# A change to a kernel

A Trainium2 kernel in raw Bass. Each change is traced through the code before it is run; then its result is given, and at the end why.

## The inputs

The reference program's inputs, by name, type and shape:

~~~text
x: float32 [1, 1024, 128]
cond_1024: float32 [1, 128]
ctx_1024: float32 [1, 6404, 128]
L0_xcond_q_mu: float32 [1, 1, 128]
L0_xcond_q_logsig: float32 [1, 1, 128]
L0_xcond_lnkv_g: float32 [128]
L0_xcond_lnkv_b: float32 [128]
L0_xcond_lnq_g: float32 [128]
L0_xcond_lnq_b: float32 [128]
L0_xcond_lnm_g: float32 [128]
L0_xcond_lnm_b: float32 [128]
L0_xcond_lnp_g: float32 [128]
L0_xcond_lnp_b: float32 [128]
L0_xcond_wk: float32 [128, 128]
L0_xcond_bk: float32 [128]
L0_xcond_wv: float32 [128, 128]
L0_xcond_bv: float32 [128]
L0_xcond_wq: float32 [128, 128]
L0_xcond_bq: float32 [128]
L0_xcond_wu: float32 [128, 128]
L0_xcond_bu: float32 [128]
L0_xcond_w1: float32 [128, 128]
L0_xcond_b1: float32 [128]
L0_xcond_w2: float32 [128, 128]
L0_xcond_b2: float32 [128]
L0_ffn_ln1_w: float32 [128]
L0_ffn_ln1_b: float32 [128]
L0_ffn_q_w: float32 [128, 128]
L0_ffn_q_b: float32 [128]
L0_ffn_k_w: float32 [128, 128]
L0_ffn_k_b: float32 [128]
L0_ffn_v_w: float32 [128, 128]
L0_ffn_v_b: float32 [128]
L0_ffn_o_w: float32 [128, 128]
L0_ffn_o_b: float32 [128]
L0_ffn_ln2_w: float32 [128]
L0_ffn_ln2_b: float32 [128]
L0_ffn_router_w: float32 [128, 16]
L0_ffn_fc1_w: float32 [16, 128, 512]
L0_ffn_fc1_b: float32 [16, 512]
L0_ffn_fc2_w: float32 [16, 512, 128]
L0_ffn_fc2_b: float32 [16, 128]
L1_xcond_ln1_w: float32 [128]
L1_xcond_ln1_b: float32 [128]
L1_xcond_ln2_w: float32 [128]
L1_xcond_ln2_b: float32 [128]
L1_xcond_Wq: float32 [1024, 128]
L1_xcond_Wkv: float32 [2048, 128]
L1_xcond_Wo: float32 [128, 1024]
L1_ffn_rW1: float32 [128, 256]
L1_ffn_rb1: float32 [256]
L1_ffn_rW2: float32 [256, 4]
L1_ffn_rb2: float32 [4]
L1_ffn_We1: float32 [4, 128, 512]
L1_ffn_be1: float32 [4, 512]
L1_ffn_We2: float32 [4, 512, 128]
L1_ffn_be2: float32 [4, 128]
~~~

## The kernel

This version passes the check below. Parts that the changes do not touch are left out, as marked.

~~~python
import concourse.bass as bass
from concourse import mybir
from contextlib import ExitStack
F32 = mybir.dt.float32
F32R = mybir.dt.float32r
BF16 = mybir.dt.bfloat16
U32 = mybir.dt.uint32
ALU = mybir.AluOpType
ACT = mybir.ActivationFunctionType
AX = mybir.AxisListType.X
ds = bass.ds
P = 128
D = 128
TOKENS = 1024
TT = TOKENS // P
# ... lines 16 to 26 left out
GROUP = 4
NG = H0 // GROUP
# ... lines 29 to 67 left out
class Core:
    def __init__(self, nc, ctx):
        self.nc, self.ctx, self.signals, self.names = nc, ctx, {}, 0
        self.ps = ctx.enter_context(nc.psum_tensor("banks", [P, 8, 512], F32))
# ... lines 72 to 87 left out
def load_constants(k, A):
    loaded, made = k.sig("constants_loaded"), k.sig("constants_made")
    with k.nc.Block() as block:
# ... lines 91 to 98 left out
        def _(pool):
            pool.memset(k.ident[:], 0.0).then_inc(made.sem, 1)
# ... lines 101 to 103 left out
            pool.affine_select(out=k.ident[:], in_=k.ident[:], compare_op=ALU.not_equal, fill=1.0, base=0,
# ... lines 105 to 108 left out
def layernorm_rows(k, src, dst, gain=None, shift=None):
    step, rooted = k.sig("norm_step"), k.sig("norm_rooted")
    over = [P, TT, D]
    with k.nc.Block() as block:
        @block.vector
        def _(v):
# ... lines 115 to 126 left out
            if gain is not None:
                step.link(v, v.tensor_tensor(dst, dst, shift.unsqueeze(1).to_broadcast(over), ALU.add))
# ... lines 129 to 135 left out
def transpose_rows(k, src, dst, gain=None, shift=None):
    turned, kept = k.sig("turned"), k.sig("turned_kept")
    with k.nc.Block() as block:
        @block.tensor
        def _(pe):
            for t in range(TT):
                pe.transpose(k.ps[:, t // 4, t % 4 * P:(t % 4 + 1) * P], src[:, t, :],
                             k.ident[:]).then_inc(turned.sem, 1)
        @block.vector
        def _(v):
            v.wait_ge(turned.sem, turned.at(4))
            if gain is None:
                v.tensor_copy(dst[:, 0:512], k.ps[:, 0, :]).then_inc(kept.sem, 1)
            else:
                v.tensor_scalar(dst[:, 0:512], k.ps[:, 0, :], gain, shift, ALU.mult, ALU.add).then_inc(kept.sem, 1)
        @block.scalar
        def _(act):
            act.wait_ge(turned.sem, turned.at(TT))
            if gain is None:
                act.activation(dst[:, 512:1024], k.ps[:, 1, :], ACT.Copy).then_inc(kept.sem, 1)
            else:
                act.activation(dst[:, 512:1024], k.ps[:, 1, :], ACT.Identity, bias=shift,
                               scale=gain).then_inc(kept.sem, 1)
    turned.total += TT
    kept.total += 2
# ... lines 161 to 193 left out
def load_context(k, A, rows, rest):
# ... lines 195 to 197 left out
    with k.nc.Block() as block:
# ... lines 199 to 205 left out
        def _(v):
            def shift(n):
                _, parts, a, tiles = pieces[n]
                v.wait_ge(rooted.sem, rooted.at(n + 1))
                v.scalar_tensor_tensor(out=k.shift[0:parts, a:a + tiles], in0=k.moments[0:parts, a:a + tiles, 0],
                                       scalar=-1.0, in1=k.stat[0:parts, 2, a:a + tiles], op0=ALU.mult,
                                       op1=ALU.mult).then_inc(shifted.sem, 1)
            for n, (piece, parts, a, tiles) in enumerate(pieces):
# ... lines 214 to 222 left out
                if n:
                    shift(n - 1)
            shift(len(pieces) - 1)
# ... lines 226 to 232 left out
        def _(act):
            for n, (piece, parts, a, tiles) in enumerate(pieces):
                act.wait_ge(shifted.sem, shifted.at(n + 1))
                for t in range(tiles):
                    last = act.activation(piece[:, t, :], piece[:, t, :], ACT.Identity,
                                          bias=k.shift[0:parts, a + t:a + t + 1],
# ... lines 239 to 243 left out
def slot_keys_values(k, rows, rest, k_high, k_low, values):
# ... lines 245 to 250 left out
    with ExitStack() as ctx:
        staged = k.sb("staged_rows", [P, 2, PREP, D], ctx=ctx)
        inputs = k.sb("slot_inputs", [P, 2, W], ctx=ctx)
        turned = k.ps[:, 0:2, :].rearrange("p b c -> p (b c)")
# ... lines 255 to 258 left out
        with nc.Block() as block:
# ... lines 260 to 263 left out
            def stage_and_keep(act, i, r, tiles, parts):
# ... lines 265 to 271 left out
                act.activation(k.zT[:, ds(at, width(tiles, parts))], turned[:, 0:width(tiles, parts)],
# ... lines 273 to 282 left out
            def turn(pe, i, r, tiles, parts):
# ... lines 284 to 287 left out
                for t in range(tiles):
                    last = pe.transpose(turned[:, t * P:t * P + parts], staged[0:parts, r, t, :],
                                        k.ident[0:parts, 0:parts])
# ... lines 291 to 305 left out
            def take_input(v, i, r, tiles, parts):
# ... lines 307 to 309 left out
                v.tensor_scalar(inputs[:, r, 0:width(tiles, parts)], turned[:, 0:width(tiles, parts)],
# ... lines 311 to 531 left out
def slot_attention(k, A, whole=True):
    with ExitStack() as ctx:
# ... lines 534 to 545 left out
        turned = k.sb("slots_turned", [P, TOKENS], ctx=ctx)
# ... lines 547 to 566 left out
        def take_queries(v, half, bank):
            cols = slice(half * 512, (half + 1) * 512)
            split_columns(k, v, bank, k.col("L0_xcond_bq"), 1.0, turned[:, cols], q_high[:, cols], q_low[:, cols])
# ... lines 570 to 581 left out
        for _ in range(ITERATIONS):
# ... lines 583 to 586 left out
            slot_normalise(k, total, vsum, turned, inverse)
            project_rows(k, turned, k.square("L0_xcond_wu"), take_update)
            layernorm_rows(k, slots[:], normed[:])
            transpose_rows(k, normed, turned, k.col("L0_xcond_lnm_g"), k.col("L0_xcond_lnm_b"))
            gelu_columns(k, k.square("L0_xcond_w1"), turned, k.col("L0_xcond_b1"), total,
                         add_to_slots("L0_xcond_b2", "cond_1024"))
            project_rows(k, total, k.square("L0_xcond_w2"), take_sum)
            layernorm_rows(k, normed[:], slots[:], gain=k.row("L0_xcond_lnp_g"), shift=k.row("L0_xcond_lnp_b"))
# ... lines 595 to 598 left out
def causal_attention(k, xaT, values, context, sent):
    nc = k.nc
    parts = nc.dram_tensor("query_key_parts", [4, P, TOKENS], F32, kind="Internal").ap()
    S = {name: k.sig("causal_" + name) for name in (
        "parted", "loaded_even", "loaded_odd", "cleared", "fill", "peak", "peaked", "negated", "turned", "shift", "score", "expd",
        "added", "kept", "back", "inverted", "context", "grouped")}
    LOADED, LOADS = ("loaded_even", "loaded_odd"), 6 * 16
    def inc(name, instruction):
        instruction.then_inc(S[name].sem, 1)
    def wait(engine, name, n):
        if n > 0:
            engine.wait_ge(S[name].sem, S[name].at(n))
    zeroed, keys_cleared = k.sig("experts_zeroed"), k.sig("causal_keys_cleared")
    with ExitStack() as ctx:
        zeros = k.sb("expert_zeros", [P, E0 * CAP * D // P], ctx=ctx)
        queries = [k.sb("queries", [P, GROUP, TOKENS], F32R, ctx=ctx) for _ in range(2)]
        keys = [k.sb("keys", [P, GROUP, TOKENS], F32R, ctx=ctx) for _ in range(2)]
        with ExitStack() as inner:
            whole = k.sb("split_whole", [P, TOKENS], ctx=inner)
            split = k.sb("split_parts", [P, 4, TOKENS], F32R, ctx=inner)
            for n, (w, b, scale) in enumerate((("L0_ffn_q_w", "L0_ffn_q_b", float(HD0) ** -0.5),
                                               ("L0_ffn_k_w", "L0_ffn_k_b", 1.0))):
                def take(v, half, bank):
                    cols = slice(half * 512, (half + 1) * 512)
                    split_columns(k, v, bank, k.col(b), scale, whole[:, cols], split[:, 2 * n, cols],
                                  split[:, 2 * n + 1, cols])
                project_columns(k, k.square(w), xaT, take)
            with nc.Block() as block:
                @block.sync
                def _(sp):
                    sp.dma_start(parts.rearrange("n p t -> p n t"), split[:].bitcast(F32)).then_inc(S["parted"].sem, 16)
                    sp.wait_ge(S["parted"].sem, 16)
                @block.gpsimd
                def _(pool):
                    for tile in keys:
                        pool.memset(tile[:].bitcast(F32), 0.0).then_inc(keys_cleared.sem, 1)
                    pool.wait_ge(keys_cleared.sem, 2)
                    for tile in keys:
                        pool.memset(tile[64:65].bitcast(F32), 1.0).then_inc(keys_cleared.sem, 1)
                    pool.wait_ge(keys_cleared.sem, 4)
                @block.vector
                def _(v):
                    inc("cleared", v.memset(zeros[:], 0.0))
                    for tile in queries:
                        inc("cleared", v.memset(tile[:].bitcast(F32), 0.0))
                    wait(v, "cleared", 3)
            S["cleared"].total += 3
        probs = k.sb("causal_probs", [P, 2, GROUP, TOKENS], ctx=ctx)
        value = k.sb("causal_value", [P, TT, 2, GROUP * 32], ctx=ctx)
        peaks = k.sb("causal_peaks", [P, GROUP, 64 + TT], ctx=ctx)
        out_sb = k.sb("causal_out", [P, TOKENS], ctx=ctx)
        inverse = k.sb("causal_inverse", [P, TT, GROUP], ctx=ctx)
        mask = k.sb("causal_mask", [P, 2, P], BF16, ctx=ctx)
        ident = k.sb("identity_short", [P, P], BF16, ctx=ctx)
        whole_mask = k.sb("whole_mask", [P, 2, P], ctx=ctx)
        piece_peaks = k.sb("causal_piece_peaks", [P, GROUP, TT, 2], ctx=ctx)
        spread = k.ps[:, 0:4, :]
        turned = k.ps[:, 4:6, :]
        out = k.ps[:, 6:8, :]
        with nc.Block() as block:
            @block.gpsimd
            def _(pool):
                pool.memset(whole_mask[:], 0.0).then_inc(S["cleared"].sem, 1)
                wait(pool, "cleared", 1)
                for n, sign in enumerate((1, -1)):
                    pool.affine_select(out=whole_mask[:, n, :], in_=whole_mask[:, n, :], compare_op=ALU.is_ge,
                                       fill=NEG, base=0, pattern=[[-sign, P]],
                                       channel_multiplier=sign).then_inc(S["cleared"].sem, 1)
                wait(pool, "cleared", 3)
                pool.tensor_copy(mask[:], whole_mask[:]).then_inc(S["cleared"].sem, 1)
                pool.tensor_copy(ident[:], k.ident[:]).then_inc(S["cleared"].sem, 1)
                pool.memset(peaks[:], 0.0).then_inc(S["cleared"].sem, 1)
                pool.memset(piece_peaks[:], NEG).then_inc(S["cleared"].sem, 1)
                wait(pool, "cleared", 7)
        S["cleared"].total += 7
        def pieces(a, b):
            return [(x, min(b, (x // 512 + 1) * 512)) for x in [a] + [c for c in (512,) if a < c < b]]
        for_peaks = [(h, t, a, b) for h in range(GROUP) for t in range(TT) for a, b in pieces(0, (t + 1) * P)]
        for_probs = [(j, h, a, b) for j in range(TT) for h in range(GROUP) for a, b in pieces(0, TOKENS - j * P)]
        NP = len(for_peaks)
# ... lines 679 to 685 stand in the diff
            for tile, order in ((queries[r], (0, 1, 0)), (keys[r], (2, 2, 3))):
                for n, part in enumerate(order):
                    sp.dma_start(tile[n * HD0:(n + 1) * HD0].bitcast(F32), parts[part, g * 32:(g + 1) * 32, :]
                                 .rearrange("(h r) t -> r h t", r=HD0)) \
                      .then_inc(S[LOADED[r]].sem, 16)
        def fill(pe, g, n):
            h, t, a, b = for_peaks[n]
            r = g % 2
            if n == 0:
                wait(pe, LOADED[r], LOADS * (g // 2 + 1))
            wait(pe, "peak", NP * g + n - 1)
            diagonal = b == (t + 1) * P
            last = pe.matmul(spread[:, n % 2, 0:b - a], queries[r][:, h, t * P:(t + 1) * P], keys[r][:, h, a:b],
                             start=True, stop=not diagonal)
            if diagonal:
                last = pe.matmul(spread[:, n % 2, b - a - P:b - a], ident[:], mask[:, 0, :], start=False, stop=True)
            inc("fill", last)
        def turn_peaks(pe, g, h):
            wait(pe, "negated", GROUP * g + h + 1)
            if h:
                wait(pe, "shift", GROUP * g + h)
            else:
                wait(pe, "context", g - 1)
            for t in range(TT):
                last = pe.transpose(turned[0:65, t // 4, t % 4 * P:(t % 4 + 1) * P], peaks[:, h, t:t + 65], k.ident[:])
            inc("turned", last)
        def score(pe, g, n):
            j, h, a, b = for_probs[n]
            r = g % 2
            if n == 0:
                wait(pe, "shift", GROUP * (g + 1))
            wait(pe, "expd", NP * g + n - 1)
            last = pe.matmul(spread[:, 2 + n % 2, 0:b - a], keys[r][:, h, j * P:(j + 1) * P],
                             queries[r][:, h, j * P + a:j * P + b], start=True, stop=a > 0)
            if a == 0:
                last = pe.matmul(spread[:, 2 + n % 2, 0:P], ident[:], mask[:, 1, :], start=False, stop=True)
            inc("score", last)
        def add(pe, g, j):
            wait(pe, "expd", NP * g + until[j + 1])
            if j == 0:
                wait(pe, "kept", g)
                wait(pe, "grouped", g + 1)
            for a, b in pieces(j * P, TOKENS):
                for h in range(GROUP):
                    last = pe.matmul(out[32 * h:32 * h + 32, a // 512, a % 512:(b - 1) % 512 + 1],
                                     value[:, j, g % 2, 32 * h:32 * h + 32], probs[:, j % 2, h, a - j * P:b - j * P],
                                     start=j == 0, stop=j == (3 if a < 512 else TT - 1))
            inc("added", last)
        def tensor_group(pe, g):
            after = None if g == NG - 1 else 0 if g is None else g + 1
            behind = 0 if g is None else BEHIND
# ... lines 737 to 744 stand in the diff
                    if m > PER_HEAD and m % PER_HEAD == 3:
                        turn_peaks(pe, after, m // PER_HEAD - 1)
            if g is not None:
# ... lines 748 to 762 stand in the diff
                                        turned[64:65], ACT.Copy))
        def scalar_group(act, g):
            after = None if g == NG - 1 else 0 if g is None else g + 1
            behind = 0 if g is None else BEHIND
            for n in range(NP + behind):
                if g is not None and n < NP:
                    j, h, a, b = for_probs[n]
                    wait(act, "score", NP * g + n + 1)
                    if h == 0 and a == 0:
                        wait(act, "added", TT * g + max(j - 1, 0))
                    inc("expd", act.activation(probs[:, j % 2, h, a:b], spread[:, 2 + n % 2, 0:b - a], ACT.Exp))
                m = n - behind - 2
                if after is not None and m > PER_HEAD and m % PER_HEAD == 3:
                    shift(act, after, m // PER_HEAD - 1)
            if after is not None:
                shift(act, after, GROUP - 1)
            if g is not None:
                wait(act, "added", TT * (g + 1))
                wait(act, "back", g)
                inc("kept", act.activation(out_sb[:].rearrange("p (b c) -> p b c", b=2), out, ACT.Copy))
        def vector_group(v, g):
            after = None if g == NG - 1 else 0 if g is None else g + 1
            if after is not None:
                for n, (h, t, a, b) in enumerate(for_peaks):
                    wait(v, "fill", NP * after + n + 1)
                    inc("peak", v.reduce_max(piece_peaks[:, h, t, a // 512:a // 512 + 1], spread[:, n % 2, 0:b - a],
                                             axis=AX))
                    if b == TOKENS:
                        wait(v, "peak", NP * after + n + 1)
                        wait(v, "turned", GROUP * after)
                        inc("peaked", v.reduce_max(peaks[:, h, 64:64 + TT], piece_peaks[:, h], axis=AX))
                        wait(v, "peaked", GROUP * after + h + 1)
                        inc("negated", v.tensor_scalar(peaks[:, h, 64:64 + TT], peaks[:, h, 64:64 + TT], -1.0, None,
                                                       ALU.mult))
            if g is not None:
                wait(v, "back", g + 1)
                rows = turned.rearrange("p b (t h c) -> p (b t) h c", t=4, h=GROUP)
                inc("inverted", v.reciprocal(inverse[:], rows[:, :, :, HD0]))
                wait(v, "inverted", g + 1)
                inc("context", v.tensor_tensor(
                    context[:, :, g * GROUP * HD0:(g + 1) * GROUP * HD0].rearrange("p t (h c) -> p t h c", h=GROUP),
                    rows[:, :, :, 0:HD0], inverse[:].unsqueeze(3).to_broadcast([P, TT, GROUP, HD0]), ALU.mult))
        def pool_group(pool, g):
            if g is not None:
                wait(pool, "added", TT * (g - 1))
                inc("grouped", pool.tensor_copy(value[:, :, g % 2, :], values[:, :, g * GROUP * 32:(g + 1) * GROUP * 32]))
        def groups(engine, part):
            for g in (None,) + tuple(range(NG)):
                part(engine, g)
        with nc.Block() as block:
            @block.sync
            def _(sp):
                load(sp, 0)
                sp.dma_start(sent[0:E0 * CAP, :].rearrange("(p r) d -> p (r d)", p=P), zeros[:]).then_inc(zeroed.sem, 16)
                for g in range(1, NG):
                    load(sp, g)
                sp.wait_ge(zeroed.sem, 16)
            @block.tensor
            def _(pe):
                groups(pe, tensor_group)
            @block.scalar
            def _(act):
                groups(act, scalar_group)
            @block.vector
            def _(v):
                groups(v, vector_group)
            @block.gpsimd
            def _(pool):
                groups(pool, pool_group)
def route(k, xt, xtT, router, weights, scatter, gather):
    nc = k.nc
    with ExitStack() as ctx:
        sb = lambda name, shape, dtype=F32: k.sb(name, shape, dtype, ctx=ctx)
        logits = sb("logits", [P, TT, E0])
        best = sb("best", [P, TT, 8])
        place = sb("best_place", [P, TT, 8], U32)
        placef = sb("best_placef", [P, TT, 2])
        probs = sb("router_probs", [P, TT, E0])
        total = sb("router_total", [P, TT, 1])
        chosen = sb("chosen", [P, TT, 2 * E0])
        before = sb("chosen_before", [P, TT + 1, 2 * E0])
        location = sb("location", [P, TT, 2 * E0])
        product = sb("route_product", [P, TT, 2 * E0])
        kept = sb("kept", [P, TT, 2])
# ... lines 847 to 901 left out
        with nc.Block() as block:
# ... lines 903 to 909 left out
            def _(v):
# ... lines 911 to 920 left out
                keep(k, v, v.reduce_sum(kept[:], both(chosen), axis=AX))
# ... lines 922 to 932 left out
                keep(k, v, v.tensor_tensor(slot[:], slot[:], kept[:], ALU.mult))
                keep(k, v, v.tensor_copy(gather[:], slot[:]))
                keep(k, v, v.tensor_scalar(kept[:], kept[:], -1.0, 1.0, ALU.mult, ALU.add))
                keep(k, v, v.tensor_tensor(spare[:], spare[:], kept[:], ALU.mult))
# ... lines 937 to 939 left out
def sixteen_experts(k, A, xt, weights, scatter, gather, sent, back):
# ... lines 941 to 943 left out
    S = {name: k.sig("expert_" + name) for name in (
        "sent", "rows", "biases", "bias_scaled", "turned", "input", "up", "gelu", "down", "scaled", "stored", "back")}
    LOADED = [k.sig(f"expert_loaded_{r}") for r in range(RING)]
    with ExitStack() as ctx:
# ... lines 948 to 988 left out
        def turn_rows(pe):
            pe.wait_ge(S["rows"].sem, 16 * E0)
            for e in range(E0):
                pe.transpose(k.ps[:, e // 4, e % 4 * P:(e % 4 + 1) * P], rows[:, e, :], k.ident[:]) \
                  .then_inc(S["turned"].sem, 1)
            pe.wait_ge(S["input"].sem, S["input"].at(4))
        def keep_turned(copy, engine, banks):
            for b in banks:
                engine.wait_ge(S["turned"].sem, S["turned"].at(4 * b + 4))
# ... lines 998 to 1033 left out
        with nc.Block() as block:
# ... lines 1035 to 1056 left out
            def _(pool):
# ... lines 1058 to 1063 left out
                for t in range(TT):
                    for n in range(2):
                        pool.indirect_dma_start(
                            out=back[:, t, n, :], out_offset=None, in_=got,
                            in_offset=bass.IndirectOffsetOnAxis(ap=gather[:, t, n:n + 1], axis=0)) \
                            .then_inc(S["back"].sem, 16)
                pool.wait_ge(S["back"].sem, 2 * TT * 16)
def causal_layer(k, A):
    with ExitStack() as outer:
# ... lines 1073 to 1075 left out
        turned = k.sb("hidden_turned", [P, TOKENS], ctx=outer)
        layernorm_rows(k, k.x[:], hidden[:])
        layernorm_rows(k, hidden[:], normed[:])
        transpose_rows(k, normed, turned, k.col("L0_ffn_ln1_w"), k.col("L0_ffn_ln1_b"))
        with ExitStack() as ctx:
            values = k.sb("values_by_head", [P, TT, H0 * 32], ctx=ctx)
            context = k.sb("attention_context", [P, TT, D], ctx=ctx)
# ... lines 1083 to 1092 left out
            project_rows(k, turned, k.square("L0_ffn_v_w"), take_values)
            causal_attention(k, turned, values, context, sent)
            transpose_rows(k, context, turned)
# ... lines 1096 to 1098 left out
        project_rows(k, turned, k.square("L0_ffn_o_w"), take_output)
        layernorm_rows(k, hidden[:], normed[:], gain=k.row("L0_ffn_ln2_w"), shift=k.row("L0_ffn_ln2_b"))
        transpose_rows(k, normed, turned)
        with ExitStack() as ctx:
# ... lines 1103 to 1106 left out
            back = k.sb("experts_back", [P, TT, 2, D], ctx=ctx)
# ... lines 1108 to 1113 left out
            route(k, normed, turned, router, weights, scatter, gather)
            sixteen_experts(k, A, normed, weights, scatter, gather, sent, back)
            with k.nc.Block() as block:
                @block.vector
                def _(v):
                    over = [P, TT, D]
                    keep(k, v, v.tensor_tensor(k.x[:], k.x[:], hidden[:], ALU.add))
                    for n in range(2):
                        keep(k, v, v.tensor_tensor(normed[:], back[:, :, n, :],
                                                   weights[:, :, n:n + 1].to_broadcast(over), ALU.mult))
                        keep(k, v, v.tensor_tensor(k.x[:], k.x[:], normed[:], ALU.add))
def dense_experts(k, A):
# ... lines 1126 to 1128 left out
    with ExitStack() as ctx:
# ... lines 1130 to 1210 left out
        with nc.Block() as block:
            @block.tensor
            def _(pe):
                for t in range(TT):
                    pe.transpose(k.ps[0:E1, t // 4, t % 4 * P:(t % 4 + 1) * P], probs[:, t, :],
                                 k.ident[:]).then_inc(S["down"].sem, 1)
# ... lines 1217 to 1288 left out
def perceiver_attention(k, A, rows):
# ... lines 1290 to 1298 left out
    with ExitStack() as ctx:
# ... lines 1300 to 1346 left out
        def inc(name, instruction, n=1):
            instruction.then_inc(S[name].sem, n)
        def wait(engine, name, value):
            if not isinstance(value, int) or value > 0:
                engine.wait_ge(S[name].sem, value)
# ... lines 1352 to 1555 left out
        def tensor_between(pe, pair, h, hp, g, gp, after, weights):
# ... lines 1557 to 1562 left out
            if g is not None:
                wait(pe, "peaked", S["peaked"].at(2) + g * 2)
                for t in range(TT):
                    last = pe.transpose(fills[0:65, t // 4, t % 4 * P:(t % 4 + 1) * P], peak[:, t:t + 65], k.ident[:])
                inc("shifted", last)
            if after:
# ... lines 1569 to 1590 left out
        def scalar_between(act, next_pair, h, hp, g, gp, after):
# ... lines 1592 to 1602 left out
            if after:
                scalar_queries(act, g + 1, hp_of(gp))
        def vector_between(v, h, hp, g, gp, after):
# ... lines 1606 to 1621 left out
            if after:
# ... lines 1623 to 1663 left out
        with nc.Block() as block:
            @block.sync
            def _(sp):
                def part(sp, pair, h, hp, g, gp, after, before):
# ... lines 1668 to 1679 left out
                    if after:
# ... lines 1681 to 1686 left out
            def _(pool):
                def part(pool, pair, h, hp, g, gp, after, before):
# ... lines 1689 to 1701 left out
            def _(pe):
                def part(pe, pair, h, hp, g, gp, after, before):
# ... lines 1704 to 1710 left out
                    tensor_between(pe, pair, h, hp, g, gp, after, weights)
# ... lines 1712 to 1716 left out
            def _(act):
                def part(act, pair, h, hp, g, gp, after, before):
# ... lines 1719 to 1721 left out
                    scalar_between(act, 0 if h is None else pair + 1, h, hp, g, gp, after)
                run(act, part)
            @block.vector
            def _(v):
                def part(v, pair, h, hp, g, gp, after, before):
# ... lines 1727 to 1729 left out
                    vector_between(v, h, hp, g, gp, after)
# ... lines 1731 to 1738 left out
def build(nc, A, out, stages=(1, 2, 3, 4)):
    with ExitStack() as ctx:
# ... lines 1741 to 1744 left out
        k.ident = k.sb("identity", [P, P])
# ... lines 1746 to 1750 left out
        k.shift = k.sb("row_shift", [P, CT + 1])
# ... lines 1752 to 1808 left out
~~~

## The check

Each version is built for the chip and then run in the instruction-level simulator with its race detector on. The run must end, and the outputs must be finite and agree with the reference within bounds. A version can fail by a data race, a semaphore race, a deadlock, NaN or inf, wrong values, a read of memory that it has not written, or a refusal by the build. The simulator fills memory that was never written with NaN and refuses most reads of bytes that still belong to an earlier tile.

## Change 1, to the kernel above

~~~diff
--- before.py
+++ after.py
@@ -679,7 +679,7 @@
         assert len(for_probs) == NP
         PER_HEAD = NP // GROUP
         until = [sum(piece[0] < j for piece in for_probs) for j in range(TT + 1)]
-        BEHIND = 8
+        BEHIND = 2
         def load(sp, g):
             r = g % 2
             wait(sp, "score", NP * (g - 1))
@@ -737,8 +737,10 @@
             for n in range(NP + behind):
                 if g is not None and n < NP:
                     score(pe, g, n)
-                if g is not None and n + 1 in [u + 4 for u in until[1:TT]]:
+                if g is not None and n + 1 - 4 in until[1:TT]:
                     add(pe, g, until.index(n + 1 - 4) - 1)
+                if g and n == 5:
+                    turn_back(pe, g - 1)
                 m = n - behind
                 if after is not None and m >= 0:
                     fill(pe, after, m)
@@ -748,15 +750,16 @@
                 add(pe, g, TT - 1)
             if after is not None:
                 turn_peaks(pe, after, GROUP - 1)
-            if g is not None:
-                wait(pe, "kept", g + 1)
-                if after is not None:
-                    wait(pe, "shift", GROUP * (after + 1))
-                wait(pe, "context", g)
-                for t in range(TT):
-                    last = pe.transpose(turned[:, t // 4, t % 4 * P:(t % 4 + 1) * P], out_sb[:, t * P:(t + 1) * P],
-                                        k.ident[:])
-                inc("back", last)
+            if g is not None and after is None:
+                turn_back(pe, g)
+        def turn_back(pe, g):
+            wait(pe, "kept", g + 1)
+            wait(pe, "shift", GROUP * min(g + 2, NG))
+            wait(pe, "context", g)
+            for t in range(TT):
+                last = pe.transpose(turned[:, t // 4, t % 4 * P:(t % 4 + 1) * P], out_sb[:, t * P:(t + 1) * P],
+                                    k.ident[:])
+            inc("back", last)
         def shift(act, g, h):
             wait(act, "turned", GROUP * g + h + 1)
             inc("shift", act.activation(queries[g % 2][64:65, h, :].rearrange("p (b c) -> p b c", b=2),
~~~

### Trace

1. Hunks, in order.
 - `BEHIND = 8` becomes 2: the lag of `fill` on the tensor queue (`m = n - behind`) and of `shift` on the scalar queue (`m = n - behind - 2`); spread banks 0 to 3 and semaphores fill, peak, turned, shift.
 - The `add` test is respelled; the new `if g and n == 5: turn_back(pe, g - 1)` moves the transposes into `turned` (banks 4 and 5) and the `back` increment.
 - The tail block becomes `turn_back`, called at a group's end only when `after is None`; waits kept, shift and context.

2. Constants. `pieces(0, TOKENS - j * P)` gives two pieces for j = 0..3 (1024, 896, 768, 640 columns) and one for j = 4..7, so for_probs has 4·8 + 4·4 = 48 entries. for_peaks has per head 4·1 + 4·2 = 12, so also 48. NP = 48, PER_HEAD = 12. `until` is 0, 8, 16, 24, 32, 36, 40, 44, 48. The definition of H0 is left out, but `parts[part, g * 32:(g + 1) * 32, :]` takes 32 of 128 rows per group, rearranged as (h r) with four heads, so HD0 = 8. Context columns of GROUP * HD0 = 32 out of D = 128 then give NG = 4.

3. Does the respelled `add` test change anything? Old: n + 1 in {12, 20, 28, 36, 40, 44, 48}. New: n + 1 - 4 in {8, 16, 24, 32, 36, 40, 44}. These are the same n, and the index expression that follows is unchanged. Closed by `until.index(n + 1 - 4) - 1`, which gives j = 0..6 in both.

4. Do the waits of `turn_back(pe, g)` keep their values? The old shift wait was GROUP * (after + 1) = 4(g + 2) when after exists; the new one is 4·min(g + 2, 4). For g = 0, 1, 2 these are 8, 12, 16, the same as before. For g = 3 it is 16, already the full count. kept at g + 1 and context at g are as before. For g = 0, called in tensor group 1, the waits are kept 1, shift 8, context 0 (skipped). Scalar group 0 supplies kept 1 after `wait(act, "added", TT * (g + 1))` = 8, and `add(pe, g, TT - 1)` of tensor group 0 precedes. Nothing here depends on a later tensor instruction.

5. Groups None and 0 by hand. For g = None, behind = 0 and fills 0..47 run for group 0; vector group None does 48 peaks and has no tail. In tensor group 0, after = 1 and fills start at n = 2. Fill m waits peak 48 + m - 1; vector group 0 starts straight with its peak loop, because vector group None had no `back` wait. Fill 47 comes at n = 49, the last trip of range(50). turn_peaks comes at m = 15, 27, 39, so n = 17, 29, 41. Scalar shifts come at n = 19, 31, 43, each after exp n, which needs a score the tensor queue issues after the matching turn_peaks. turn_peaks(1, 1) at n = 29 needs shift 5, issued by scalar at n = 19. Its h = 0 case waits context 0, which is skipped. Group 0 closes without a cycle; `if g and n == 5` is false for g = 0.

6. After those groups: peak = 96 once vector group 0 ends its peak loop. Vector group 0 then executes `wait(v, "back", g + 1)`, that is back 1, before reciprocal and context. VectorE's queue is strict FIFO, as the PSUM page of the Trainium skill says, and these waits sit on that one instruction stream, so vector group 1 cannot start until back reaches 1.

7. Who increments back to 1? Only `inc("back", last)` inside `turn_back`. Tensor group 0 no longer calls it, since `if g is not None and after is None` is false for g = 0 (after = 1). The first call is `turn_back(pe, 0)` in tensor group 1 at n = 5. What does the tensor queue have to pass before n = 5?

8. Tensor group 1, after = 2, behind = 2:
 - n = 0: score 0, waits shift 8 (scalar group 0's last shift) and expd 47. Met.
 - n = 1: score 1, expd 48. Scalar group 1's exp 0 waits score 49 and added 8; both come.
 - n = 2: score 2, expd 49; then m = 0, fill(2, 0): `wait(pe, LOADED[r], LOADS * (g // 2 + 1))` = 192 on loaded_even. load(2) waits score 48, met by group 0's scores. The peak wait is 96 - 1 = 95. Met.
 - n = 3: fill(2, 1): peak 96. Met by vector group 0's loop.
 - n = 4: score 4, then m = 2, fill(2, 2): `wait(pe, "peak", NP * g + n - 1)` = 96 + 1 = 97.
 - n = 5: `turn_back(pe, 0)`, which would post back 1.

9. Can peak reach 97 before n = 5? The only increment of peak is `inc("peak", v.reduce_max(piece_peaks...` in vector_group. The 97th is the first of vector group 1 (after = 2). That sits behind `wait(v, "back", g + 1)` of vector group 0, the wait of step 6. So the tensor queue at n = 4 waits for vector group 1; vector waits for back 1; back 1 is issued by the tensor queue at n = 5. The cycle has two engines and no other source for either semaphore.

10. Could the tensor engine run past the blocked fill? The Trainium skill's tensor page allows only LDWEIGHTS to be pulled ahead; MATMULs keep program order, and the transpose is a MATMUL in transpose mode. The `back` increment rides on the last transpose of turn_back, so it cannot precede fill(2, 2). With the old value 8 the first fill would stand at n = 8, after n = 5, so it is the smaller lag together with the move that closes the loop. At lag 2, three fills (m = 0, 1, 2) precede n = 5, while the two alternating spread banks let only two run ahead of vector.

11. Remaining places, briefly. `turned` is rewritten by turn_peaks(after, 0) only after context after - 1, which in group 1 is context 1, posted by vector group 0's tail: ordered, though not reached. In group 1 add for j = 0 at n = 11 waits kept 1 and grouped 2, also not reached. Up to the block, spread reuse is guarded: fill by peak two trips back, score by expd two trips back, and the matmuls use banks other than those of `turned`. Operands of turn_back are those of the removed block, so legality and space do not change.

12. Weighing: no earlier race, unwritten read or refusal was found in groups None and 0. The cycle does not depend on timing: it is met in tensor group 1 at n = 4 on every schedule, peak stopping at 96 with 97 wanted and back at 0 with 1 wanted. The forecast is a deadlock.

Verdict before the run: it deadlocks (chance of passing: 2 in 100).

### Result

The version deadlocked.

~~~text
DeadlockException: Deadlock detected!
simulate(): machine quiescent with 27 timeline(s) still parked — deadlock:
  core 0 I-3607: parked on SemWait { wait: SyncWait { sync_type: semaphore, id: 159, ant_name: Some("causal_score"), wait_mode: sem_ge_imm, wait_value: Some(96), wait_reg: None }, receive_overhead_ns: 0 }
  core 0 I-4156: parked on SemWait { wait: SyncWait { sync_type: semaphore, id: 154, ant_name: Some("causal_peak"), wait_mode: sem_ge_imm, wait_value: Some(97), wait_reg: None }, receive_overhead_ns: 29 }
  core 0 I-5210: parked on SemWait { wait: SyncWait { sync_type: semaphore, id: 159, ant_name: Some("causal_score"), wait_mode: sem_ge_imm, wait_value: Some(54), wait_reg: None }, receive_overhead_ns: 8 }
  core 0 I-5766: parked on SemWait { wait: SyncWait { sync_type: semaphore, id: 163, ant_name: Some("causal_back"), wait_mode: sem_ge_imm, wait_value: Some(1), wait_reg: None }, receive_overhead_ns: 7 }
[cut]
~~~

## Trying a fix

Steps 8 and 9 found it: I-4156 is `fill(2, 2)` wanting causal_peak 97, I-5766 the vector wait for causal_back 1. The repair must issue `turn_back` before the third fill; `n == 4` suffices, since its call precedes `fill` within the trip, and lag 2 stays.

~~~diff
--- before.py
+++ after.py
@@ -740,5 +740,5 @@
                 if g is not None and n + 1 - 4 in until[1:TT]:
                     add(pe, g, until.index(n + 1 - 4) - 1)
-                if g and n == 5:
+                if g and n == 4:
                     turn_back(pe, g - 1)
                 m = n - behind
~~~

At n = 4 `turn_back` now precedes the fill that wants 97. Its kept, shift and context waits rest on earlier groups, so back arrives and vector resumes. `turn_peaks(after, 0)` at n = 17 still waits for the context that reads `turned`, and scalar reuses `out_sb` only after back. The remaining risk is a hidden ordering fault in groups 1 to 3 at lag 2; the loads, spread banks and shifts recount cleanly, so a pass is likely. Chance of passing: 93 in 100.

The patched version passed the check.

The run confirms that calling `turn_back` at n = 4 frees the loop at lag 2, and the check finds no second fault behind it; the patched version was not run on a chip. The patch cures the fault and adds no wait. It gives up one trip of the delay, n = 5 becoming n = 4, and keeps `BEHIND = 2`. The literal 4 is tied to that lag and would need recounting if `BEHIND` shrank.

## Why change 1 failed

The deciding rule is in the code: a wait must not precede, on its own queue, the increment that it indirectly needs. Before the change, `inc("back", last)` stood at the end of its own group, ahead of any later fill. A chip would hang likewise (not run): the Trainium skill's page on debugging hangs counts unsatisfiable semaphore waits among the causes, and MATMULs keep program order.

The trace in hindsight. Steps 6 to 9 decided it, and they hold. The parked wait for score 54 also confirms that scores 0 to 4 of group 1 had been issued. Step 2 inferred NG = 4 and HD0 = 8 around left-out lines; the parked wait for score 96 fits `load(sp, 3)`, so NG is at least 4, and the cycle does not need the exact value. The `turned` and `add` places of step 11 lie past the stop, and its account of spread reuse runs only up to the stop; the patched version leaves them standing and passes.

To carry over. When an increment is moved later in a software-pipelined loop, or the lag before it is shortened, list the waiting instructions that now precede it on its own queue and check that none needs, directly or through other engines, an increment that comes only after a wait for the moved one. Needing earlier progress of the waiting engine is allowed: in the patched version `fill(2, 1)` still precedes `turn_back` and wants peak 96, which vector posts before its wait for back 1.
